# A change to a kernel

A Trainium2 kernel in raw Bass. Each change is traced through the code before it is run; then its result is given, and at the end why.

## The inputs

The reference program's inputs, by name, type and shape:

~~~text
x: float32 [16, 112, 256]
ctx_1024: float32 [16, 375, 256]
mask_Bx1xSxS2_ff1: float32 [16, 1, 112, 375]
g_xattn: float32 [2]
g_ffn: float32 [2]
L0_xattn_Wq: float32 [256, 1024]
L0_xattn_Wk: float32 [256, 1024]
L0_xattn_Wv: float32 [256, 1024]
L0_xattn_Wo: float32 [1024, 256]
L0_xattn_bo: float32 [256]
L0_ffn_w_gate: float32 [768, 256]
L0_ffn_w_up: float32 [768, 256]
L0_ffn_w_down: float32 [256, 768]
L1_xattn_wq_w: float32 [256, 256]
L1_xattn_wq_b: float32 [256]
L1_xattn_wk_w: float32 [256, 256]
L1_xattn_wk_b: float32 [256]
L1_xattn_wv_w: float32 [256, 256]
L1_xattn_wv_b: float32 [256]
L1_xattn_wo_w: float32 [256, 256]
L1_xattn_wo_b: float32 [256]
L1_ffn_norm_weight: float32 [256]
L1_ffn_router_w: float32 [8, 256]
L1_ffn_sw1: float32 [256, 1024]
L1_ffn_sb1: float32 [1024]
L1_ffn_sw2: float32 [1024, 256]
L1_ffn_sb2: float32 [256]
L1_ffn_ew1: float32 [8, 256, 1024]
L1_ffn_eb1: float32 [8, 1024]
L1_ffn_ew2: float32 [8, 1024, 256]
L1_ffn_eb2: float32 [8, 256]
~~~

## The kernel

This version passes the check below. Parts that the changes do not touch are left out, as marked.

~~~python
import concourse.bass as bass
from concourse import mybir
from contextlib import ExitStack
F32 = mybir.dt.float32
F16 = mybir.dt.float16
U32 = mybir.dt.uint32
I32 = mybir.dt.int32
ALU = mybir.AluOpType
ACT = mybir.ActivationFunctionType
AX = mybir.AxisListType
B, S, D, NC = 16, 112, 256, 375
T = B * S
# ... lines 13 to 21 left out
HC1 = FF1 // 128
E = 8
MAXT = (2 * T + E * 127) // 128
PACK = 7
NPACK = (MAXT + PACK - 1) // PACK
# ... lines 27 to 29 left out
XR = 3
QBLK = 32
TG = 4
NG = B // TG
GW = TG * S
NP = H // 2
WS = 32.0
# ... lines 37 to 39 left out
def wait(eng, sem, n):
    if not (isinstance(n, int) and n <= 0):
        eng.wait_ge(sem, n)
class Chain:
    def __init__(self, eng, sem):
        self.eng, self.sem, self.n = eng, sem, 0
# ... lines 46 to 49 left out
def make_allocators(nc, ctx):
    def sb(name, shape, dt=F32):
        return ctx.enter_context(nc.sbuf_tensor(name, shape, dt))
    def ps(name, shape, dt=F32):
        return ctx.enter_context(nc.psum_tensor(name, shape, dt))
    def sem(name):
        return ctx.enter_context(nc.semaphore(name))
# ... lines 57 to 63 left out
def setup_phase(nc, A, x_res, ident32, ident16, gates, x_in, g_in):
    with ExitStack() as ctx:
        sb, ps, sem = make_allocators(nc, ctx)
# ... lines 67 to 81 left out
def norm_phase(nc, tag, x_res, ident32, xh, xl, n_out=None, rms_w=None, quant=None, weights=((), 0), start=None,
               quantiser=None):
    with ExitStack() as ctx:
        sb, ps, sem = make_allocators(nc, ctx)
# ... lines 86 to 99 left out
        scaled, w_hi, w_lo, rms_in, tanh_done = (sem(f"{tag}_{n}") for n in (
# ... lines 101 to 189 left out
        def _(act):
            def split(i):
# ... lines 192 to 196 left out
                nc.scalar.activation(hi, st, ACT.Copy).then_inc(w_hi, 1)
# ... lines 198 to 219 left out
        def _(pe):
            for j in range(NG * KD):
                g, k = j // KD, j % KD
                pe.wait_ge(xn_ready, TG * (g + 1))
# ... lines 224 to 240 left out
def attention0_phase(nc, A, x_res, xh, xl, ident32, tanh_g, ctx16, start):
    SC = float(DH0) ** -0.5 / (WS * WS)
    PW = 384
    with ExitStack() as ctx:
        sb, ps, sem = make_allocators(nc, ctx)
# ... lines 246 to 256 left out
        gate = sb("a0_gate", [S, 1])
# ... lines 258 to 267 left out
        on = sb("a0_on", [S, IN0])
# ... lines 269 to 276 left out
        (ctx_in, bo_in, zeroed, ctx_hi, ctx_lo, scored, max_ready, exp_done,
         p_transposed, pt_hi, pt_lo, pv_done, job_done, job_hi, job_lo,
         o_ready, chain, bo_scaled, bo_added, ctx_kept) = (sem(f"a0_{n}") for n in names)
# ... lines 280 to 302 left out
        def _(sp):
            sp.dma_start(ctx32[:], A["ctxT"][:, :, 0:NC].rearrange("k p n -> p k n")).then_inc(ctx_in, 16)
            sp.dma_start(bo[:], A["L0_xattn_bo"].partition_broadcast(S)).then_inc(bo_in, 16)
            for b in range(B):
                sp.wait_ge(ctx_lo, b + 1)
# ... lines 308 to 310 left out
                wait(sp, ctx_kept, 16 * b)
                sp.dma_start(ctx16[b], cx[:, b % 2, :, :, :].rearrange("p a k n -> p (a k n)")).then_inc(ctx_kept, 16)
            sp.wait_ge(ctx_kept, 16 * B)
        @block.tensor
        def _(pe):
# ... lines 316 to 343 left out
            def job(name, b):
                i = NUMBER[name, b]
                wait(pe, job_lo, i - 1)
# ... lines 347 to 355 left out
            def scores(g):
                b, p = divmod(g, NP)
                pe.wait_ge(job_lo, max(NUMBER[f"K{p}", b], NUMBER[f"Q{p // 4}", b]) + 1)
                wait(pe, exp_done, 2 * g)
# ... lines 360 to 367 left out
            def transposes(g):
                for i in range(2):
                    pe.wait_ge(exp_done, 2 * g + i + 1)
                    wait(pe, pt_lo, 2 * (g - 1) + i + 1)
# ... lines 372 to 375 left out
            def weighted_values(g):
                b, p = divmod(g, NP)
                for i in range(2):
                    h = 2 * p + i
                    pe.wait_ge(pt_lo, 2 * g + i + 1)
                    if h == 0:
                        pe.wait_ge(job_lo, NUMBER["V02", b] + 1)
                        wait(pe, o_ready, 2 * b - 1)
                    if h == 8:
                        pe.wait_ge(job_lo, NUMBER["V12", b] + 1)
                        wait(pe, o_ready, 2 * b)
# ... lines 387 to 407 left out
        def _(act):
# ... lines 409 to 425 left out
            def exponentials(g):
                for i in range(2):
                    act.wait_ge(max_ready, 2 * g + i + 1)
                    h = 2 * (g % NP) + i
                    nc.scalar.activation(p32[:, g % 2, i, 0:NC], ps_s[0:S, i, 0:NC], ACT.Exp,
                                         bias=nb[:, g % 2, i:i + 1], scale=SC,
                                         accum_out=rsum[:, h:h + 1]).then_inc(exp_done, 1)
            def transposed_high(g):
                for i in range(2):
                    act.wait_ge(p_transposed, 2 * g + i + 1)
                    wait(act, pv_done, 2 * (g - 2) + i + 1)
# ... lines 437 to 471 left out
        def _(dve):
# ... lines 473 to 499 left out
            def maxima(g):
                for i in range(2):
                    dve.wait_ge(scored, 2 * g + i + 1)
                    wait(dve, max_ready, 2 * (g - 1) + i + 1)
# ... lines 504 to 510 left out
            def normalise(g):
                b, half = g // NP, (g % NP) // 4
# ... lines 513 to 516 left out
                nc.vector.tensor_tensor(
                    on[:, 512 * half:512 * half + 512].rearrange("p (h d) -> p h d", h=8),
                    ps_o[0:S, half, :].rearrange("p (h d) -> p h d", h=8),
                    rinv[:, hh].unsqueeze(2).to_broadcast([S, 8, DH0]), ALU.mult).then_inc(o_ready, 1)
# ... lines 521 to 541 left out
def feed_forward0_phase(nc, A, x_res, xh, xl, ident32, tanh_g):
    with ExitStack() as ctx:
        sb, ps, sem = make_allocators(nc, ctx)
# ... lines 545 to 552 left out
        gate = sb("f0_gate", [S, 1])
# ... lines 554 to 562 left out
        (job_done, copied, reduced, mx_part, mx_all, chain, scal, g_rounded, g_int, sig_done, u_rounded, t_done,
         g2_rounded, w_done, o_rounded, o_split, down_done, x_done,
         sig_raw, g2_int, o_hi) = (sem(f"f0_{n}") for n in names)
# ... lines 566 to 569 left out
        def _(pe):
            def group(g):
                for j in range(NJ):
                    w, o = (wup, wgt)[j // OC0], j % OC0
                    wait(pe, copied, g * NJ + (j - 5))
# ... lines 575 to 581 left out
            for t in range(B):
# ... lines 583 to 590 left out
                mm.then_inc(down_done, 1)
# ... lines 592 to 600 left out
        def _(act):
# ... lines 602 to 624 left out
            for g in range(NG):
# ... lines 626 to 629 left out
                nc.scalar.activation(oh[:, g, :, :], G[:, :, cc], ACT.Identity, bias=m_neg[:]).then_inc(o_hi, 1)
# ... lines 631 to 650 left out
        def add_down(dve, g):
            for t in range(g * TG, (g + 1) * TG):
                dve.wait_ge(down_done, t + 1)
# ... lines 654 to 656 left out
        def _(dve):
# ... lines 658 to 666 left out
            dve.wait_ge(reduced, 2 * NG)
# ... lines 668 to 685 left out
            nc.vector.tensor_reduce(mx[:, 2:3], omx[:, 0, :], AX.X, ALU.max).then_inc(mx_part, 1)
# ... lines 687 to 698 left out
            nc.vector.tensor_reduce(mx[:, 3:4], omx[:, 1, :], AX.X, ALU.max).then_inc(mx_part, 1)
# ... lines 700 to 712 left out
class WeightQuantiser:
    NAMES = ("L0_ffn_w_up", "L0_ffn_w_gate", "L0_ffn_w_down")
    def __init__(self, nc, A, wup, wgt, wdn, ident32):
        self.nc, self.A, self.out, self.ident32 = nc, A, (wup, wgt, wdn), ident32
    def allocate(self, sb, ps, sem):
# ... lines 718 to 724 left out
        self.w_in = [sem(f"qw_w_in{m}") for m in range(3)]
        (self.chain, self.scales, self.divided, self.rounded, self.whole, self.ready, self.transposed, self.hi_done,
         self.lo_done) = (sem(f"qw_{n}") for n in ("chain", "scales", "divided", "rounded", "whole", "ready",
# ... lines 728 to 779 left out
    def transpose(self, pe):
        for n, (m, k, c0, srcs) in enumerate(self.groups):
            pe.wait_ge(self.ready, m + 1)
            wait(pe, self.lo_done, n - 3)
# ... lines 784 to 800 left out
def attention1_phase(nc, A, x_res, xh, xl, ident32, ident16, tanh_g, ctx16, out, kept):
    SC = float(DH1) ** -0.5 / (WS * WS)
# ... lines 803 to 807 left out
    with ExitStack() as ctx:
        sb, ps, sem = make_allocators(nc, ctx)
# ... lines 810 to 815 left out
        bias = sb("a1_bias", [128, 3, KD])
        bias_q = sb("a1_bias_q", [128, 2, KD])
        bo, bo_g = sb("a1_bo", [S, D]), sb("a1_bo_g", [S, D])
        gate = sb("a1_gate", [S, 1])
# ... lines 820 to 832 left out
        on = sb("a1_on", [S, D])
# ... lines 834 to 842 left out
        (small_in, zeroed, own_made, scored, masked, max_ready, exp_done, p_transposed, pt_hi, hi_taken, pt_lo,
         pv_done, job_done, q_masked, job_hi, job_lo, o_ready, chain, bias_ready, bo_scaled,
         bo_added) = (sem(f"a1_{n}") for n in names)
        ctx_in = [sem(f"a1_ctx_in{i}") for i in range(2)]
        mask_in = [sem(f"a1_mask_in{i}") for i in range(2)]
# ... lines 848 to 867 left out
        def _(sp):
            def load(b):
                if b >= 2:
                    sp.wait_ge(job_done, NUMBER["V1", b - 2] + 1)
                sp.dma_start(cx[:, b % 2, :, :, :].rearrange("p a k n -> p (a k n)"), ctx16[b]
                             ).then_inc(ctx_in[b % 2], 16)
                wait(sp, masked, NP * (b - 1))
                sp.dma_start(maskt[:, b % 2, :], A["mask"][b]).then_inc(mask_in[b % 2], 16)
            sp.dma_start(bias_in[:], A["L1_qkv_bT"]).then_inc(small_in, 16)
            load(0)
            sp.dma_start(bo[:], A["L1_xattn_wo_b"].partition_broadcast(S)).then_inc(small_in, 16)
            def keep(b):
                sp.wait_ge(job_lo, NUMBER["W", b] + 1)
                sp.dma_start(out[b], x_res[:, b, :]).then_inc(kept, 16)
# ... lines 882 to 888 left out
        def _(pe):
            def job(name, b):
                i, c = NUMBER[name, b], b % 2
                wait(pe, job_lo, i)
# ... lines 893 to 922 left out
            def scores(g):
                b, p = divmod(g, NP)
                c, half = b % 2, p // 4
                pe.wait_ge(job_lo, max(NUMBER[f"K{half}", b], NUMBER["Q", b]) + 1)
                wait(pe, masked, g)
                for n, (q, k) in enumerate(((qh, kh), (qh, kl), (ql, kh))):
                    for i in range(2):
                        r = 2 * (p % 4 // 2) + i
                        rows = slice(32 * r, 32 * r + 32)
# ... lines 932 to 935 left out
            def transposes(g):
                wait(pe, pt_lo, g - 1)
# ... lines 938 to 950 left out
            def weighted_values(g):
# ... lines 952 to 954 left out
                if p == 0:
                    pe.wait_ge(job_lo, NUMBER["V0", b] + 1)
                    wait(pe, o_ready, b)
# ... lines 958 to 979 left out
        def _(act):
            def high(name, b):
# ... lines 982 to 993 left out
                elif name == "Q":
                    for par in range(2):
                        for k in range(KD):
                            nc.scalar.activation(q32[:, par, k, :], ps_j[:, k * S:(k + 1) * S], ACT.Identity,
                                                 bias=bias_q[:, par, k:k + 1], scale=own[:, par:par + 1]
# ... lines 999 to 1001 left out
                else:
                    for k in range(KD):
                        last = nc.scalar.activation(oth[:, k, :], ps_j[:, k * S:(k + 1) * S], ACT.Identity,
                                                    bias=bias[:, 2, k:k + 1])
                    last.then_inc(job_hi, 1)
            def exponentials(g):
                for i in range(2):
                    act.wait_ge(max_ready, 2 * g + i + 1)
                    nc.scalar.activation(p32[:, g % 2, i, 0:NC], s2[:, g % 2, i, :], ACT.Exp,
                                         bias=nb[:, g % 2, i:i + 1], scale=-1.0).then_inc(exp_done, 1)
            def transposed(g):
                return ps_t[0:KV, 2 * (g % 2):2 * (g % 2) + 2, 0:NKV * S].rearrange("p i (t s) -> p i t s", t=NKV)
            def probabilities_high(g):
                act.wait_ge(p_transposed, g + 1)
                wait(act, pv_done, g - 1)
# ... lines 1017 to 1021 left out
            nc.scalar.mul(bias[:], bias_in[:], WS).then_inc(bias_ready, 1)
# ... lines 1023 to 1052 left out
        def _(dve):
# ... lines 1054 to 1085 left out
            def maxima(g):
# ... lines 1087 to 1090 left out
                wait(dve, max_ready, 2 * (g - 1))
                r = g % 2
                nc.vector.tensor_tensor(s1[:, r], ps_s[0:S, :, 0:NC],
                                        maskt[:, b % 2:b % 2 + 1, :].to_broadcast([S, 2, NC]), ALU.mult
                                        ).then_inc(masked, 1)
                dve.wait_ge(masked, g + 1)
                link(nc.vector.tensor_scalar(fill[:, r], s1[:, r], 0.0, FILL, ALU.is_equal, ALU.mult))
                wait(dve, exp_done, 2 * (g - 1))
# ... lines 1099 to 1104 left out
            def normalise(b):
# ... lines 1106 to 1108 left out
                nc.vector.tensor_tensor(on[:].rearrange("p (h d) -> p h d", h=H), o[:, :, 0:DH1],
                                        rinv[:].unsqueeze(2).to_broadcast([S, H, DH1]), ALU.mult).then_inc(o_ready, 1)
            dve.wait_ge(bias_ready, 1)
            dve.wait_ge(own_made, 6)
            for par in range(2):
                nc.vector.tensor_scalar(bias_q[:, par, :], bias[:, 0, :], own[:, par:par + 1], None, ALU.mult
                                        ).then_inc(bias_ready, 1)
            nc.vector.tensor_scalar(bo_g[:], bo[:], tanh_g[0:S, 1:2], None, ALU.mult).then_inc(bo_scaled, 1)
            link(nc.vector.tensor_scalar(gate[:], tanh_g[0:S, 1:2], 1.0 / (WS * WS), None, ALU.mult))
            dve.wait_ge(zeroed, CONSTS)
            for name, b in FIRST:
                low(name, b)
            for g in range(SLOTS):
                if g < G:
                    maxima(g)
                for name, b in slot_job(g):
                    low(name, b)
# ... lines 1126 to 1132 stand in the diff
    with ExitStack() as ctx:
        sb, ps, sem = make_allocators(nc, ctx)
        norm = x_all[0:S]
        where = norm[:].rearrange("p t d -> p (t d)").bitcast(F16)
        at_row = where[:, 0:2 * B * 128].rearrange("p (n r) -> p n r", r=128)
        at_tile = where[:, 2 * B * 128:2 * B * (128 + 3 * MAXT)].rearrange("p (n a m) -> p n a m", a=3, m=MAXT)
# ... lines 1139 to 1148 left out
        num_e, num_t = sb("m_num_e", [128, E]), sb("m_num_t", [128, MAXT])
# ... lines 1150 to 1153 left out
        part16 = sb("m_part16", [S, 2, 2, B], F16)
        pos_tile, pos_row = sb("m_pos_tile", [S, 2, B]), sb("m_pos_row", [S, 2, B], F16)
        token, lane = sb("m_token", [S, 2, B], F16), sb("m_lane", [S, 128], F16)
        found_token, unfilled = sb("m_found_token", [128, MAXT]), sb("m_unfilled", [128, MAXT])
        tile_hot = sb("m_tile_hot", [128, MAXT, E])
        wts, tmp = sb("m_wts", [S, B, E]), sb("m_tmp", [S, B, E])
        before, ones = sb("m_before", [S, 128], F16), sb("m_ones", [S, 128], F16)
        sums = sb("m_sums", [128, 2, B, E])
        count = sb("m_count", [128, B, E])
        tiles, ends, base = sb("m_tiles", [128, E]), sb("m_ends", [128, 2, E]), sb("m_base", [128, E])
        slot, pos = sb("m_slot", [S, B, E]), sb("m_pos", [S, 2, B])
# ... lines 1165 to 1196 stand in the diff
        block = ctx.enter_context(nc.Block())
        def source(c):
            return (E if c < 4 else c // 4 - 1), c % 4
        def place(part, c):
            e, q = source(c)
            e = SHARED if e == E else e
            if q < KD:
                return w1[part][q][:, e, :]
            return w2[:, e, 4 * (q - KD):4 * (q - KD) + 4, part, :]
# ... lines 1206 to 1213 left out
        def _(sp):
            sp.dma_start(nw[:], A["norm_wT"]).then_inc(small_in, 16)
            sp.dma_start(rw32[:], A["router_wT"]).then_inc(small_in, 16)
            sp.dma_start(b2_32, A["b2"]).then_inc(small_in, 16)
            sp.dma_start(b1[:], A["b1T"]).then_inc(small_in, 16)
            def store_rows(g):
                if g < NG // 2:
                    sp.wait_ge(normed, TG * (g + 1))
                else:
                    sp.wait_ge(normed_act, TG * (g + 1 - NG // 2))
                sp.dma_start(rows.rearrange("(t p) d -> p t d", p=S)[:, g * TG:(g + 1) * TG], norm[:, g * TG:(g + 1) * TG]
                             ).then_inc(rows_out, 16)
            for c in range(NW):
                if c in (3, 4):
                    store_rows(2 * (c - 3))
                    store_rows(2 * (c - 3) + 1)
# ... lines 1230 to 1236 stand in the diff
            pool.wait_ge(numbered, 1)
            nc.gpsimd.affine_select(out=before[:], in_=before[:], compare_op=ALU.is_gt, fill=0.0, base=0,
                                    pattern=[[1, 128]], channel_multiplier=-1).then_inc(consts, 1)
            nc.gpsimd.memset(ones[:], 1.0).then_inc(consts, 1)
            nc.gpsimd.iota(num_e[:], pattern=[[1, E]], base=0, channel_multiplier=0,
                           allow_small_or_imprecise_dtypes=True).then_inc(consts, 1)
            nc.gpsimd.iota(num_t[:], pattern=[[1, MAXT]], base=0, channel_multiplier=0,
                           allow_small_or_imprecise_dtypes=True).then_inc(consts, 1)
            nc.gpsimd.memset(wT[:, 1], 0.0).then_inc(consts, 1)
            nc.gpsimd.memset(wT[:, 0], 1.0).then_inc(consts, 1)
            nc.gpsimd.iota(token[:], pattern=[[0, 2], [S, B]], base=1, channel_multiplier=1,
                           allow_small_or_imprecise_dtypes=True).then_inc(consts, 1)
# ... lines 1249 to 1273 stand in the diff
        @block.tensor
        def _(pe):
            def transpose(g):
                if g < 2:
                    pe.wait_ge(normed, TG * (g + 1))
                else:
                    pe.wait_ge(normed_act, TG * (g - 1))
                for k in range(KD):
                    j = g * KD + k
                    wait(pe, x_lo, j - 3)
                    for i in range(TG):
                        mm = nc.tensor.transpose(p2[:, j % 4, i * S:(i + 1) * S],
                                                 norm[:, g * TG + i, k * 128:(k + 1) * 128], ident32[0:S, 0:S])
                    mm.then_inc(x_transposed, 1)
            def route():
                pe.wait_ge(rw_ready, 1)
                pe.wait_ge(x_lo, NG * KD)
# ... lines 1291 to 1298 left out
            def rank():
                pe.wait_ge(consts, 8)
                pe.wait_ge(both_ready, 1)
                for i, m in enumerate((before, ones)):
# ... lines 1303 to 1305 left out
            def move_weights():
                pe.wait_ge(wts_ready, 1)
                pe.wait_ge(chain, COUNTED)
                for g in range(NG):
                    wait(pe, wt_lo, g - 1)
                    for i in range(TG):
                        mm = nc.tensor.transpose(px[0:E, g % 2, i * S:(i + 1) * S], wts[:, g * TG + i, :],
                                                 ident32[0:S, 0:S])
                    mm.then_inc(wt_moved, 1)
            def find():
                pe.wait_ge(wt_lo, NG)
                pe.wait_ge(tiles_placed, 3)
                for n in range(2 * B):
                    pe.wait_ge(rows_placed, n // B + 1)
# ... lines 1320 to 1322 left out
                mm.then_inc(located, 1)
            def up(n):
                g, j = divmod(n, HC1)
                pe.wait_ge(x_lo, KD * (g + 1))
                if n == 0:
                    pe.wait_ge(w_lo, KD)
                wait(pe, relu_done, n - 1)
                jj = slice(j * 128, (j + 1) * 128)
                products(nc, p1[:, n % 2, 0:GW], [
                    (w1[0][k][:, SHARED, jj], w1[1][k][:, SHARED, jj], xh[:, k, g * GW:(g + 1) * GW],
                     xl[:, k, g * GW:(g + 1) * GW]) for k in range(KD)]).then_inc(up_done, 1)
            def second(n):
                g, j = divmod(n, HC1)
                if n == 0:
                    pe.wait_ge(x_lo, NG * KD)
                    pe.wait_ge(w_lo, 4)
                if j == 0:
                    wait(pe, added, g * TG)
                pe.wait_ge(h_lo, n + 1)
# ... lines 1342 to 1353 left out
                mm.then_inc(down_done, 1)
# ... lines 1355 to 1370 left out
        def _(act):
            def split(c):
                act.wait_ge(arrived[c % LB], 16 * (c // LB + 1))
                if c >= NW - 4 + KD:
                    act.wait_ge(down_done, STEPS)
                elif c >= NW - 4:
                    act.wait_ge(up_done, STEPS)
                nc.scalar.activation(place(0, c), staged(c), ACT.Copy, scale=scale_of(c)).then_inc(w_hi, 1)
            def high_x(g):
                for k in range(KD):
                    j = g * KD + k
                    act.wait_ge(x_transposed, j + 1)
                    nc.scalar.activation(xh[:, k, g * GW:(g + 1) * GW], p2[:, j % 4, 0:GW], ACT.Copy).then_inc(x_hi, 1)
            def hidden(n):
                j = n % HC1
                act.wait_ge(up_done, n + 1)
                wait(act, h_lo, n - 1)
                nc.scalar.activation(h32[:, n % 2, :], p1[:, n % 2, 0:GW], ACT.Relu, bias=b1[:, E, j:j + 1],
                                     scale=1.0 / WS).then_inc(relu_done, 1)
                act.wait_ge(relu_done, n + 1)
                wait(act, down_done, n - RING + 1)
                nc.scalar.activation(hh[:, n % RING, :], h32[:, n % 2, :], ACT.Copy).then_inc(h_hi, 1)
# ... lines 1393 to 1403 left out
            nc.scalar.activation(b2[:, 0], b2_32, ACT.Copy, scale=WS).then_inc(b2_hi, 1)
            act.wait_ge(scale_ready, 1)
            act.wait_ge(kept, 16 * B)
# ... lines 1407 to 1420 left out
            for n in range(3, STEPS):
# ... lines 1422 to 1424 left out
                if n == MOVE_AT:
                    act.wait_ge(consts, 8)
                    for g in range(NG):
                        act.wait_ge(wt_moved, g + 1)
                        nc.scalar.activation(wT[0:E, 0, g * TG:(g + 1) * TG, :].rearrange("p t s -> p (t s)"),
# ... lines 1430 to 1433 left out
        def _(dve):
            def split(c):
                dve.wait_ge(w_hi, c + 1)
                nc.vector.scalar_tensor_tensor(out=place(1, c), in0=staged(c), scalar=scale_of(c), in1=place(0, c),
                                               op0=ALU.mult, op1=ALU.subtract).then_inc(w_lo, 1)
            def low_x(g):
                for k in range(KD):
                    j = g * KD + k
                    dve.wait_ge(x_hi, j + 1)
                    nc.vector.tensor_tensor(xl[:, k, g * GW:(g + 1) * GW], p2[:, j % 4, 0:GW],
                                            xh[:, k, g * GW:(g + 1) * GW], ALU.subtract).then_inc(x_lo, 1)
            def low(n):
                dve.wait_ge(h_hi, n + 1)
                nc.vector.tensor_tensor(hl[:, n % RING, :], h32[:, n % 2, :], hh[:, n % RING, :], ALU.subtract
# ... lines 1448 to 1456 stand in the diff
                    nc.vector.tensor_tensor(wT[0:E, 1, g * TG:(g + 1) * TG, :].rearrange("p t s -> p (t s)"),
                                            px[0:E, g % 2, 0:GW],
                                            wT[0:E, 0, g * TG:(g + 1) * TG, :].rearrange("p t s -> p (t s)"),
                                            ALU.subtract).then_inc(wt_lo, 1)
            stat = Chain(dve, stat_chain)
            link = Chain(dve, chain)
            bias = Chain(dve, bias_chain)
# ... lines 1464 to 1491 left out
            nc.vector.scalar_tensor_tensor(out=b2[:, 1], in0=b2_32, scalar=WS, in1=b2[:, 0], op0=ALU.mult,
# ... lines 1493 to 1498 left out
            dve.wait_ge(kept, 16 * B)
# ... lines 1500 to 1507 left out
            nc.vector.tensor_scalar(gate[:], tanh_g[0:S, 3:4], 1.0 / WS, None, ALU.mult).then_inc(gate_made, 1)
# ... lines 1509 to 1557 left out
            assert link.n == COUNTED + 3
# ... lines 1559 to 1573 left out
            link(nc.vector.scalar_tensor_tensor(out=slot[:], in0=base[0:S].unsqueeze(1).to_broadcast([S, B, E]),
# ... lines 1575 to 1578 left out
            for i in range(2):
                link(nc.vector.tensor_tensor(tmp[:], hot[:, i], slot[:], ALU.mult))
                link(nc.vector.tensor_reduce(pos[:, i], tmp[:], AX.X, ALU.add))
# ... lines 1582 to 1584 left out
            nc.vector.scalar_tensor_tensor(out=pos_row[:], in0=pos_tile[:], scalar=-128.0, in1=pos[:], op0=ALU.mult,
                                           op1=ALU.add).then_inc(parts_ready, 1)
            low(9)
            dve.wait_ge(rows_out, 16 * NG)
            dve.wait_ge(x_transposed, NG * KD)
            dve.wait_ge(parts_ready, 1)
# ... lines 1591 to 1600 stand in the diff
            dve.wait_ge(gate_made, 1)
            for n in range(10, STEPS + LAG + 1):
                if n < STEPS:
                    low(n)
                for c in CHUNKS.get(n, ()):
# ... lines 1606 to 1619 stand in the diff
                    bias(nc.vector.tensor_copy(share[:], px[:, 1, MAXT:2 * MAXT]))
                    nc.vector.tensor_scalar(pick[:], found_token[:], -1.0, 0.0, ALU.add, ALU.max).then_inc(index_ready, 1)
                    bias(nc.vector.tensor_tensor(share[:], share[:], px[:, 1, 2 * MAXT:3 * MAXT], ALU.add))
                    nc.vector.tensor_scalar(share[:], share[:], tanh_g[:, 3:4], 1.0 / WS, ALU.mult, ALU.mult)
# ... lines 1624 to 1637 stand in the diff
        sb, ps, sem = make_allocators(nc, ctx)
        xth, xtl = sb("e_xth", [128, 2, D], F16), sb("e_xtl", [128, 2, D], F16)
        h32 = sb("e_h32", [128, 4, 512])
        hh, hl = sb("e_hh", [128, HR, FF1], F16), sb("e_hl", [128, HR, FF1], F16)
        y, half = sb("e_y", [128, YR, D]), sb("e_half", [128, 2, D])
        px = ps("e_px", [128, 2, 512])
        p1 = ps("e_p1", [128, 4, 512])
        p2 = ps("e_p2", [128, 2, 512])
        names = ("x_transposed", "x_hi", "x_lo", "up_done", "relu_done", "h_hi", "h_lo", "down_done", "half_ready",
                 "y_ready", "y_out")
        (x_transposed, x_hi, x_lo, up_done, relu_done, h_hi, h_lo, down_done, half_ready, y_ready,
         y_out) = (sem(f"e_{n}") for n in names)
        block = ctx.enter_context(nc.Block())
        @block.sync
        def _(sp):
            sp.wait_ge(y_out, 16 * MAXT)
        @block.tensor
        def _(pe):
            experts = [pe.snap(pe.value_load(tile_expert[0:1, n:n + 1], min_val=0, max_val=8 ** PACK - 1))
                       for n in range(NPACK)]
            w1f = [[w1[part][k][:].rearrange("p e n -> p (e n)") for k in range(KD)] for part in range(2)]
            w2f = w2[:].rearrange("p e j a n -> p (e j a n)")
            at1, at2, pair = {}, {}, {}
            def expert(i):
                e = pe.snap(experts[i // PACK] // 8 ** (i % PACK) % 8)
                at1[i], at2[i] = pe.snap(e * FF1), pe.snap(e * (HC1 * 2 * D))
            def transpose(i):
                pe.wait_ge(xt_in[i % XR], 16 * (i // XR + 1))
                wait(pe, x_lo, i - 1)
                for k in range(KD):
                    mm = nc.tensor.transpose(px[:, i % 2, k * 128:(k + 1) * 128],
                                             xt32[:, i % XR, k * 128:(k + 1) * 128], ident32[:])
                mm.then_inc(x_transposed, 1)
            def up(i, j):
                if j == 0:
                    pe.wait_ge(x_lo, i + 1)
                if j % 4 == 0:
                    wait(pe, relu_done, HC1 * (i - 2) + j + 4)
# ... lines 1676 to 1680 left out
                if j % 4 == 3:
                    mm.then_inc(up_done, 1)
            def down(i, j):
                if j == 0:
                    wait(pe, y_ready, i - 1)
                if j % 4 == 0:
                    pe.wait_ge(h_lo, 2 * i + j // 4 + 1)
# ... lines 1688 to 1690 left out
            def down_low(i, j):
                mm = nc.tensor.matmul(p2[:, i % 2, 0:D], hl[:, i % HR, j * 128:(j + 1) * 128], pair[i, j][:, 0:D],
                                      start=False, stop=(j == HC1 - 1))
                if j == HC1 - 1:
                    mm.then_inc(down_done, 1)
# ... lines 1696 to 1710 left out
        def _(act):
            def split_x(i):
                act.wait_ge(x_transposed, i + 1)
                wait(act, up_done, 2 * (i - 1))
                nc.scalar.activation(xth[:, i % 2, :], px[:, i % 2, 0:D], ACT.Copy).then_inc(x_hi, 1)
            def relu(i, j):
                c = j // 4
                if j % 4 == 0:
                    act.wait_ge(up_done, 2 * i + c + 1)
                    wait(act, h_lo, 2 * (i - 2) + c + 1)
                nc.scalar.activation(h32[:, 2 * (i % 2) + c, (j % 4) * 128:(j % 4 + 1) * 128],
                                     p1[:, 2 * (i % 2) + c, (j % 4) * 128:(j % 4 + 1) * 128], ACT.Relu,
                                     bias=tile_b1[:, i, j:j + 1], scale=1.0 / WS).then_inc(relu_done, 1)
            def high(i, c):
                act.wait_ge(relu_done, HC1 * i + 4 * c + 4)
                wait(act, down_done, i - HR + 1)
                nc.scalar.activation(hh[:, i % HR, c * 512:(c + 1) * 512], h32[:, 2 * (i % 2) + c, :], ACT.Copy
                                     ).then_inc(h_hi, 1)
# ... lines 1729 to 1740 left out
        def _(dve):
# ... lines 1742 to 1745 left out
            def low(i, c):
                dve.wait_ge(h_hi, 2 * i + c + 1)
                wait(dve, down_done, i - HR + 1)
                nc.vector.tensor_tensor(hl[:, i % HR, c * 512:(c + 1) * 512], h32[:, 2 * (i % 2) + c, :],
                                        hh[:, i % HR, c * 512:(c + 1) * 512], ALU.subtract).then_inc(h_lo, 1)
            def low_half(i):
                dve.wait_ge(down_done, i + 1)
                wait(dve, y_ready, i - 1)
                nc.vector.tensor_scalar(half[:, i % 2, :], p2[:, i % 2, D:2 * D], share[:, i:i + 1], None, ALU.mult
                                        ).then_inc(half_ready, 1)
            def result(i):
                dve.wait_ge(half_ready, i + 1)
                wait(dve, y_out, 16 * (i - YR + 1))
                nc.vector.scalar_tensor_tensor(out=y[:, i % YR, :], in0=p2[:, i % 2, 0:D], scalar=share[:, i:i + 1],
                                               in1=half[:, i % 2, :], op0=ALU.mult, op1=ALU.add).then_inc(y_ready, 1)
# ... lines 1761 to 1772 left out
        @block.gpsimd
        def _(pool):
            def gather(i):
                pool.wait_ge(x_transposed, i - XR + 1)
                nc.gpsimd.indirect_dma_start(xt32[:, i % XR, :], None, rows,
# ... lines 1778 to 1783 stand in the diff
                pool.wait_ge(y_ready, i + 1)
                wait(pool, y_out, 16 * i)
                nc.gpsimd.indirect_dma_start(out.rearrange("t p d -> (t p) d"),
                                             bass.IndirectOffsetOnAxis(target[:, i:i + 1], 0), y[:, i % YR, :], None,
                                             bounds_check=T - 1, oob_is_err=False, compute_op=ALU.add
                                             ).then_inc(y_out, 16)
def moe_phase(nc, A, x_all, xh, xl, ident32, tanh_g, rows, out, kept):
    with ExitStack() as ctx:
        sb, ps, sem = make_allocators(nc, ctx)
        tile_expert = sb("tile_expert", [1, NPACK], I32)
# ... lines 1794 to 1806 stand in the diff
        x_all = sb("x_res", [128, B, D])
        x_res = x_all[0:S]
        ident32, ident16 = sb("ident32", [128, 128]), sb("ident16", [128, 128], F16)
        gates, tanh_g = sb("gates", [128, 4]), sb("tanh_g", [128, 4])
        xh, xl = sb("xh", [128, KD, T], F16), sb("xl", [128, KD, T], F16)
        rows = nc.dram_tensor("normed_rows", (T, D), F32, kind="Internal").ap()
        ctx16 = nc.dram_tensor("ctx16", (B, 128, 2 * KD * NC), F16, kind="Internal").ap()
        x_in, g_in, kept = sem("x_in"), sem("g_in"), sem("kept")
        setup_phase(nc, A, x_res, ident32, ident16, gates, x_in, g_in)
        attention0_phase(nc, A, x_res, xh, xl, ident32, tanh_g, ctx16, (x_in, g_in, gates, tanh_g))
        feed_forward0_phase(nc, A, x_res, xh, xl, ident32, tanh_g)
        attention1_phase(nc, A, x_res, xh, xl, ident32, ident16, tanh_g, ctx16, out, kept)
        clear_semaphores(nc)
        moe_phase(nc, A, x_all, xh, xl, ident32, tanh_g, rows, out, kept)
def lay_out(inputs, np):
# ... lines 1822 to 1830 left out
    w1 = np.concatenate([g["L1_ffn_ew1"], g["L1_ffn_sw1"][None]]).reshape(E + 1, KD, 128, FF1)
    w2 = np.concatenate([g["L1_ffn_ew2"], g["L1_ffn_sw2"][None]]).reshape(E + 1, HC1, 128, D)
    a["w"] = np.concatenate([w.transpose(0, 2, 1, 3).reshape(E + 1, 128, -1) for w in (w1, w2)], axis=2)
    a["norm_wT"] = g["L1_ffn_norm_weight"].reshape(KD, 128).T
    a["b1T"] = np.concatenate([g["L1_ffn_eb1"], g["L1_ffn_sb1"][None]]).reshape(E + 1, HC1, 128).transpose(2, 0, 1)
# ... lines 1836 to 1856 left out
~~~

## The check

Each version is built for the chip and then run in the instruction-level simulator with its race detector on. The run must end, and the outputs must be finite and agree with the reference within bounds. A version can fail by a data race, a semaphore race, a deadlock, NaN or inf, wrong values, a read of memory that it has not written, or a refusal by the build. The simulator fills memory that was never written with NaN and refuses most reads of bytes that still belong to an earlier tile.

## Change 1, to the kernel above

~~~diff
--- before.py
+++ after.py
@@ -1126,7 +1126,7 @@
                 if 0 <= g - 2 < G and (g - 2) % NP == NP - 1:
                     normalise((g - 2) // NP)
 def moe_front_phase(nc, A, x_all, xh, xl, ident32, tanh_g, w1, w2, tile_expert, tile_b1, pick, share, target, xt32,
-                    xt_in, rows, out, kept):
+                    xt_in, rows, out, kept, y, stored):
     LAG, RING = 3, 4
     NW = 4 * (E + 1)
     SHARED = E - 1
@@ -1165,32 +1165,30 @@
         tile_ex = sb("m_tile_ex", [128, MAXT])
         digit, packed = sb("m_digit", [1, MAXT]), sb("m_packed", [1, NPACK])
         b1 = sb("m_b1", [128, E + 1, HC1])
-        reach = sb("m_reach", [128, MAXT, E - 1])[:]
-        bsel = x_all[:].rearrange("p t d -> p (t d)")[:, XR * D:XR * D + MAXT * HC1 * E].rearrange(
-            "p (m j e) -> p m j e", j=HC1, e=E)
+        bsel = sb("m_bsel", [128, MAXT, E])[:]
+        reach = bsel[:, :, 0:E - 1]
         gate = sb("m_gate", [S, 1])
         h32 = sb("m_h32", [128, 2, GW])
         hh, hl = sb("m_hh", [128, RING, GW], F16), sb("m_hl", [128, RING, GW], F16)
-        y = sb("m_y", [S, TG, D])
-        b2_32 = y[0:E + 1, 0, :]
+        b2_32 = y[0][0:E + 1, 0, :]
         p1 = ps("m_p1", [128, 2, 512])
         p2 = ps("m_p2", [128, TG, 512])
         px = ps("m_px", [128, 2, 512])
         names = ("consts", "small_in", "stat_chain", "var_ready", "std_ready", "scale_ready", "normed", "normed_act",
                  "nw_ready", "rw_hi", "rw_ready", "x_transposed", "x_hi", "x_lo", "logits", "summed", "exp_done",
                  "chain", "both_ready", "ranked", "wts_ready", "wt_moved", "wt_hi", "wt_lo", "b2_hi", "b2_ready",
-                 "parts_ready", "rows_placed", "tiles_placed", "located", "index_ready", "rows_out", "tile_hot_ready", "bias_made",
+                 "parts_ready", "rows_placed", "tiles_placed", "located", "index_ready", "rows_out",
                  "numbered", "w_hi", "w_lo", "up_done", "relu_done", "h_hi", "h_lo",
-                 "down_done", "bias_chain", "added", "gate_made", "stored")
+                 "down_done", "bias_chain", "added", "gate_made")
         (consts, small_in, stat_chain, var_ready, std_ready, scale_ready, normed, normed_act, nw_ready, rw_hi,
          rw_ready, x_transposed, x_hi, x_lo, logits, summed, exp_done, chain, both_ready, ranked, wts_ready,
          wt_moved, wt_hi, wt_lo, b2_hi, b2_ready, parts_ready, rows_placed, tiles_placed, located, index_ready,
-         rows_out, tile_hot_ready, bias_made, numbered, w_hi, w_lo, up_done, relu_done,
-         h_hi, h_lo, down_done, bias_chain, added, gate_made, stored) = (sem(f"m_{n}") for n in names)
+         rows_out, numbered, w_hi, w_lo, up_done, relu_done,
+         h_hi, h_lo, down_done, bias_chain, added, gate_made) = (sem(f"m_{n}") for n in names)
         arrived = [sem(f"m_w_in{i}") for i in range(LB)]
         NSMALL = 16 * 4
         STEPS = NG * HC1
-        RANK_AT, MOVE_AT, FIND_AT, COUNTED = 5, 8, 12, 15
+        RANK_AT, MOVE_AT, FIND_AT, COUNTED = 5, 8, 14, 15
         CHUNKS = {4: [4], 6: [5], 8: [6], STEPS: [29], STEPS + 1: [30], STEPS + 2: [31], STEPS + 3: [32, 33]}
         CHUNKS.update({n: [n - 3] for n in range(10, STEPS)})
         HALF = B // 2
@@ -1230,7 +1228,6 @@
                 wait(sp, w_lo, c - LB + 1)
                 e, q = source(c)
                 sp.dma_start(stage[:, c % LB, :], A["w"][e][:, q * CH:(q + 1) * CH]).then_inc(arrived[c % LB], 16)
-            sp.wait_ge(stored, 16 * NG)
         @block.gpsimd
         def _(pool):
             nc.gpsimd.memset(before[:], 1.0).then_inc(numbered, 1)
@@ -1249,25 +1246,17 @@
             nc.gpsimd.iota(lane[:], pattern=[[1, 128]], base=0, channel_multiplier=0,
                            allow_small_or_imprecise_dtypes=True).then_inc(consts, 1)
             pool.wait_ge(rows_out, 16 * NG)
+            def add_shared(g):
+                pool.wait_ge(added, TG * (g + 1))
+                nc.gpsimd.dma_start(out[g * TG:(g + 1) * TG].rearrange("t p d -> p t d"), y[g % 2], accum_op=ALU.add
+                                    ).then_inc(stored, 16)
+            add_shared(0)
             pool.wait_ge(index_ready, 1)
             pool.wait_ge(located, 1)
             for i in range(XR):
                 nc.gpsimd.indirect_dma_start(xt32[:, i, :], None, rows,
                                              bass.IndirectOffsetOnAxis(pick[:, i:i + 1], 0)).then_inc(xt_in[i], 16)
-            def add_shared(g):
-                pool.wait_ge(added, TG * (g + 1))
-                nc.gpsimd.dma_start(out[g * TG:(g + 1) * TG].rearrange("t p d -> p t d"), y[:], accum_op=ALU.add
-                                    ).then_inc(stored, 16)
-            pool.wait_ge(tile_hot_ready, 1)
-            nc.gpsimd.tensor_tensor(bsel, tile_hot[:].unsqueeze(2).to_broadcast([128, MAXT, HC1, E]),
-                                    b1[:, 0:E, :].rearrange("p e j -> p j e").unsqueeze(1).to_broadcast(
-                                        [128, MAXT, HC1, E]), ALU.mult).then_inc(bias_made, 1)
-            for i, half in enumerate((4, 2, 1)):
-                pool.wait_ge(bias_made, i + 1)
-                nc.gpsimd.tensor_tensor(bsel[:, :, :, 0:half] if half > 1 else tile_b1[:].unsqueeze(3),
-                                        bsel[:, :, :, 0:half], bsel[:, :, :, half:2 * half], ALU.add
-                                        ).then_inc(bias_made, 1)
-            for g in range(NG):
+            for g in range(1, NG):
                 add_shared(g)
             for i in range(XR):
                 pool.wait_ge(xt_in[i], 16)
@@ -1448,9 +1437,9 @@
                                         ).then_inc(h_lo, 1)
             def add(g):
                 dve.wait_ge(down_done, g * HC1 + HC1)
-                wait(dve, stored, 16 * g)
+                wait(dve, stored, 16 * (g - 1))
                 for i in range(TG):
-                    nc.vector.tensor_scalar(y[:, i, :], p2[0:S, i, 0:D], gate[:], None, ALU.mult).then_inc(added, 1)
+                    nc.vector.tensor_scalar(y[g % 2][:, i, :], p2[0:S, i, 0:D], gate[:], None, ALU.mult).then_inc(added, 1)
             def move_low():
                 for g in range(NG):
                     dve.wait_ge(wt_hi, g + 1)
@@ -1591,10 +1580,10 @@
             link(nc.vector.tensor_tensor(at_tile[:, :, 0], num_t[0:S].unsqueeze(1).to_broadcast([S, 2 * B, MAXT]),
                                          pos_tile[:].rearrange("p i t -> p (i t)").unsqueeze(2).to_broadcast(
                                              [S, 2 * B, MAXT]), ALU.is_equal))
-            for a, value in ((1, part16[:, 0]), (2, part16[:, 1]), (0, token[:])):
+            def place_tile(a, value):
                 nc.vector.tensor_tensor(at_tile[:, :, a], at_tile[:, :, 0], value.rearrange("p i t -> p (i t)").unsqueeze(
                     2).to_broadcast([S, 2 * B, MAXT]), ALU.mult).then_inc(tiles_placed, 1)
-            for i in range(2):
+            def place_row(i):
                 nc.vector.tensor_tensor(at_row[:, i * B:(i + 1) * B, :], lane[:].unsqueeze(1).to_broadcast([S, B, 128]),
                                         pos_row[:, i, :].unsqueeze(2).to_broadcast([S, B, 128]), ALU.is_equal
                                         ).then_inc(rows_placed, 1)
@@ -1606,14 +1595,20 @@
                     split(c)
                 if n % HC1 == LAG and n > LAG:
                     add(n // HC1 - 1)
+                if n == 10:
+                    place_tile(1, part16[:, 0])
+                    place_tile(2, part16[:, 1])
                 if n == 11:
+                    place_tile(0, token[:])
+                if n in (12, 13):
+                    place_row(n - 12)
+                if n == FIND_AT + 2:
                     bias(nc.vector.tensor_tensor(reach, num_t[:].unsqueeze(2).to_broadcast([128, MAXT, E - 1]),
                                                  run[:, 0:E - 1].unsqueeze(1).to_broadcast([128, MAXT, E - 1]),
                                                  ALU.is_ge))
                     bias(nc.vector.tensor_reduce(tile_ex[:], reach, AX.X, ALU.add))
-                    nc.vector.tensor_tensor(tile_hot[:], num_e[:].unsqueeze(1).to_broadcast([128, MAXT, E]),
-                                            tile_ex[:].unsqueeze(2).to_broadcast([128, MAXT, E]), ALU.is_equal
-                                            ).then_inc(tile_hot_ready, 1)
+                    bias(nc.vector.tensor_tensor(tile_hot[:], num_e[:].unsqueeze(1).to_broadcast([128, MAXT, E]),
+                                                 tile_ex[:].unsqueeze(2).to_broadcast([128, MAXT, E]), ALU.is_equal))
                 if n == FIND_AT + 1:
                     dve.wait_ge(located, 1)
                     bias(nc.vector.tensor_copy(found_token[:], px[:, 1, 0:MAXT]))
@@ -1624,14 +1619,19 @@
                     bias(nc.vector.tensor_scalar(unfilled[:], found_token[:], 0.0, float(T + 1), ALU.is_equal, ALU.mult))
                     nc.vector.scalar_tensor_tensor(out=target[:], in0=found_token[:], scalar=-1.0, in1=unfilled[:],
                                                    op0=ALU.add, op1=ALU.add)
-                if n == FIND_AT + 2:
+                if n == FIND_AT + 3:
                     bias(nc.vector.tensor_tensor(digit[:], digit[:], tile_ex[0:1, :], ALU.mult))
                     bias(nc.vector.tensor_reduce(packed[:], digit[:].rearrange("p (a b) -> p a b", b=PACK), AX.X,
                                                  ALU.add))
                     nc.vector.tensor_copy(tile_expert[:], packed[:])
+                j = n - FIND_AT - 4
+                if 0 <= j < HC1:
+                    bias(nc.vector.tensor_tensor(bsel, tile_hot[:],
+                                                 b1[:, 0:E, j].unsqueeze(1).to_broadcast([128, MAXT, E]), ALU.mult))
+                    bias(nc.vector.tensor_reduce(tile_b1[:, :, j], bsel, AX.X, ALU.add))
             for c in range(NW - 2, NW):
                 split(c)
-def routed_experts_phase(nc, w1, w2, tile_expert, tile_b1, pick, share, target, xt32, xt_in, rows, out, ident32):
+def routed_experts_phase(nc, w1, w2, tile_expert, tile_b1, pick, share, target, xt32, xt_in, rows, out, stored, ident32):
     HR, YR = 3, 3
     LAG = 2
     with ExitStack() as ctx:
@@ -1778,6 +1778,7 @@
                                              bass.IndirectOffsetOnAxis(pick[:, i:i + 1], 0)).then_inc(xt_in[i % XR], 16)
             for i in range(XR, XR + LAG):
                 gather(i)
+            pool.wait_ge(stored, 16 * NG)
             for i in range(MAXT):
                 if i + XR + LAG < MAXT:
                     gather(i + XR + LAG)
@@ -1794,13 +1795,14 @@
         tile_b1 = sb("tile_b1", [128, MAXT, HC1])
         pick, target = sb("tile_pick", [128, MAXT], U32), sb("tile_target", [128, MAXT], U32)
         share = sb("tile_share", [128, MAXT])
+        y, stored = (sb("m_y", [S, TG, D])[:], x_all[0:S, XR:XR + TG, :]), sem("m_stored")
         xt32 = x_all[:, 0:XR, :]
         xt_in = [sem(f"tile_x_in{i}") for i in range(XR)]
         w1 = [[sb(f"w1{part}{k}", [128, E, FF1], F16) for k in range(KD)] for part in ("h", "l")]
         w2 = sb("w2", [128, E, HC1, 2, D], F16)
         moe_front_phase(nc, A, x_all, xh, xl, ident32, tanh_g, w1, w2, tile_expert, tile_b1, pick, share, target, xt32,
-                        xt_in, rows, out, kept)
-        routed_experts_phase(nc, w1, w2, tile_expert, tile_b1, pick, share, target, xt32, xt_in, rows, out, ident32)
+                        xt_in, rows, out, kept, y, stored)
+        routed_experts_phase(nc, w1, w2, tile_expert, tile_b1, pick, share, target, xt32, xt_in, rows, out, stored, ident32)
 def program(nc, A, out):
     with ExitStack() as ctx:
         sb, ps, sem = make_allocators(nc, ctx)
~~~

### Trace

1. Hunks in order.
   - `moe_front_phase` takes `y, stored` as arguments.
   - `bsel` leaves `x_all` for its own `m_bsel` [128, MAXT, E], with `reach` as its slice. `m_y` leaves the front phase. `tile_hot_ready` and `bias_made` go, `stored` moves out, and FIND_AT goes from 12 to 14.
   - SP loses `wait_ge(stored, 16 * NG)`.
   - Pool runs `add_shared(0)` before the gathers, and its bias arithmetic goes. The stores alternate `y[g % 2]`.
   - `add(g)` waits for `stored` at 16·(g−1) instead of 16·g.
   - `place_tile` and `place_row` become functions called at n = 10 to 13.
   - The tile-bias work moves to DVE at n = 16 and n = 18 to 25, and `tile_expert` to n = 17.
   - The routed phase waits for `stored` at 16·NG on Pool.
   - `y` is a pair: `m_y`, and `x_all[0:S, XR:XR + TG, :]`.

2. Numbers. MAXT = (3584 + 1016)//128 = 35 and NG = 4. In the experts phase `up_done` rises twice per tile at j % 4 == 3 and `c` covers 512 columns, so FF1 = 1024, HC1 = 8 and STEPS = 32. `add` fires where n % 8 == 3 and n > 3: n = 11, 19, 27, 35 for g = 0, 1, 2, 3. The loop ends at n = 35, so all four run.

3. Space. `m_bsel` takes 35·8·4 = 1120 bytes per partition where `m_reach` took 980. `m_y` (4096 bytes) now also lives through the experts phase. The full total there is not formed here. The visible large items are x_all at 16 KiB, xh and xl at 14 KiB together, w1 and w2 at 64 KiB each, and about 27 KiB of `e_` buffers. That is about 185 KiB, plus 4, against roughly 208 usable. No refusal is seen.

4. Does `y[1]` overwrite live data? It covers tokens 3 to 6 of x_all. `at_row` holds 2·16·128 = 4096 F16 values, 8192 bytes, which is tokens 0 to 7. So `y[1]` lies inside `at_row`, which PE reads in `find`. The first write is `add(1)` at n = 19. DVE executes `dve.wait_ge(located, 1)` at n = 15, and `located` rides on the last `find` matmul; PE matmuls complete in program order. The older `norm` readers are closed by `dve.wait_ge(rows_out, 16 * NG)` and `dve.wait_ge(x_transposed, NG * KD)`. The gathers write tokens 0 to 2 only. This overlay is ordered.

5. Are the placements done before `find`, with no cycle? `tiles_placed` gets its two increments at n = 10 and the third at n = 11. Slot 0 of `at_tile` is overwritten last, after both products have read it. `rows_placed` gets 1 at n = 12 and 2 at n = 13. `find` needs 3 and 2. DVE's `low(13)` needs only hidden step 13, before PE's step 14, and DVE first waits for `located` at n = 15. The PE loop itself is left out. With FIND_AT and the DVE wait both shifted by two, no printed line shows a cycle.

6. Tile bias. At n = 16 `reach`, `tile_ex` and `tile_hot` all go through the `bias` chain; n = 17 then reads `tile_ex`. For j = n − 18 from 0 to 7, `bsel` is [128, 35, 8] and `tile_b1[:, :, j]` is [128, 35]; each j is written once. Rewriting `bsel` follows the chained reduce. The body of `Chain.__call__` is left out. `b1` arrives with `small_in`; the DVE wait for that is in the left-out lines. All operands are SBUF tensors legal for VectorE.

7. Pool order. `add_shared(0)` waits for added ≥ 4, met at n = 11, where `add(0)` needs `down_done` ≥ 8 and no gather. Moving it ahead of the gathers makes no cycle. The accumulate into `out` needs the kept rows; DVE passed `dve.wait_ge(kept, 16 * B)` before `add(0)`, so `added` carries that order.

8. Now the `stored` waits. Previously `add(g)` waited for 16·g, all earlier stores, before its increments of `added` let Pool issue store g. At most one store was in flight. Now the values are:
   - g = 0: −16, no wait.
   - g = 1: 0, no wait.
   - g = 2: 16.
   - g = 3: 32.
   Is store 1 held until store 0 completes? Store 1 is issued after `pool.wait_ge(added, 8)`. Between the two stores Pool waits for `index_ready` and `located`, which come from DVE and PE work that never waits for `stored`. The `xt_in` waits come after the loop. So nothing holds it: both stores may be in flight, each adding 16 to the one semaphore.

9. What does `add(2)`'s wait for 16 then prove? The Trainium skill's DMA page says the 16 SDMA engines each post their own +1 and finish independently, and that with two DMAs in flight on one semaphore, a wait for the first can pass on early increments of the second. Say 12 engines finished store 0 and 4 finished store 1: the sum is 16 while four shares of store 0 still read `y[0]`. `add(2)` then writes `y[0]`. Sharing the Pool queue does not repair it; the same page says semaphore completion, not queue placement, gives the order.

10. Does a long interval close it? `add(1)` and `add(2)` are eight steps apart, so in time store 0 probably is finished. That is timing, not an edge. Store 1 is not ordered after store 0's increments, so the wait for 16 can be met by different increments. The same holds at g = 3: store 2 is issued after `add(2)` passed 16, yet store 1 may still run, and the wait for 32 mixes stores 1 and 2.

11. Remaining places. The routed phase waits for the full 64 before its first accumulate into `out`, which is unambiguous and orders the accumulates. `stored` and `m_y` are allocated in the outer scope, so both outlive the front phase; `y[1]` sits outside `xt32`. SP's lost wait is replaced by this one.

12. Weighing. Overlay, placements, bias arithmetic and the final wait close. The intermediate waits do not: one semaphore serves two stores that may be in flight, and partial counts guard reuse of two buffers. The ambiguous wait at `add(2)` is met first; the overwrite of `y[0]` is its consequence and needs an unlucky timing. The forecast is a semaphore race on `stored`, the remaining doubt being whether the detector treats stores on one Pool queue as ordered.

Verdict before the run: it fails with a semaphore race (chance of passing: 15 in 100).

### Result

The version failed with a semaphore race.

~~~text
SemaphoreRace: DVE (I-25181) waits for semaphore $234 m_stored >= 16, which can be met by Pool (I-23502) (incremented it to 16) and also by Pool (I-23515) (incremented it to 32): on hardware the wait may pass after either.
~~~

## Trying a fix

Steps 8 and 9 found it: DVE I-25181 is `add(2)` waiting for `m_stored` >= 16; Pool I-23502 is likely store 0 and I-23515 store 1, reaching 32. `add_shared` must hold each store until earlier ones finish, as `wait(pool, y_out, 16 * i)` already does for scatters.

~~~diff
--- before.py
+++ after.py
@@ -1249,4 +1249,5 @@
             def add_shared(g):
                 pool.wait_ge(added, TG * (g + 1))
+                wait(pool, stored, 16 * g)
                 nc.gpsimd.dma_start(out[g * TG:(g + 1) * TG].rearrange("t p d -> p t d"), y[g % 2], accum_op=ALU.add
                                     ).then_inc(stored, 16)
~~~

Store 1 now follows the full 16 of store 0, store 2 the full 32 and store 3 the full 48, so the waits of `add(2)` and `add(3)` each have one meaning. DVE may still fill the other buffer while a store runs. Pool waits only for its own earlier stores, so no cycle and no space are added. What remains is a second fault in the overlay, the later bias work or the phase handover, which the early stop may have hidden. Chance of passing: 88 in 100.

The patched version passed the check.

The pass confirms that no wait on `m_stored` is ambiguous now; the patched version was not run on a chip. It cures the fault: DVE still fills one buffer while the other is stored. It gives up the overlap of two stores. "`add_shared` must hold each store" is too strong: one semaphore per buffer would also do. The printed lines show no other place to mend.

## Why change 1 failed

The rule is the one on the Trainium skill's DMA page: engines finish independently, so two DMAs sharing a semaphore can fill each other's count. Before the change, `wait(dve, stored, 16 * g)` protected the buffer by admitting only one store at a time. A chip is exposed too: `add(2)` may overwrite `y[0]` while store 0 still reads it. The eight steps between `add(1)` and `add(2)` order nothing; this was not run on a chip.

The trace in hindsight. The forecast before the first run was right, and steps 8 and 9 decided it. The result settles the doubt in step 12 for this wait: the checker does not take the increments of two stores on the Pool queue as ordered.

The patched version's pass supports, in the simulator, the overlay of step 4, the placements of step 5, the bias work of step 6 and the final wait of step 11, which it keeps. Steps 5 and 6 rested partly on left-out lines: the PE loop, the body of `Chain` and the DVE wait for `b1`. Step 3 formed no full space total.

To carry over. When a single buffer becomes a pair and the reuse wait is relaxed by one trip, check whether two DMAs can now be in flight on one semaphore; if so, an intermediate count does not name which one landed, unless the later DMA's increments are ordered after the wait or after the increments that the wait counts.
